# A change to a kernel

A Trainium2 kernel in Tile for eight cores. Each change is traced through the code before it is run; then its result is given, and at the end why.

## The inputs

From the reference program:

~~~python
kernel_name = 'mk_vit_tower_postln_d1_tok_img256_r4_fcc871'
~~~

The reference program's inputs, by name, type and shape, before any split over the cores:

~~~text
x: bfloat16 [8, 64, 128, 64]
L0_tok_W: bfloat16 [64, 1152]
L0_attn_Q: bfloat16 [8, 64, 64]
L0_attn_E: bfloat16 [8, 64, 64]
L0_ffn_Wr: bfloat16 [64, 8]
L0_ffn_br: bfloat16 [8]
L0_ffn_W1: bfloat16 [8, 64, 64]
L0_ffn_b1: bfloat16 [8, 64]
L0_ffn_g1: bfloat16 [8, 64]
L0_ffn_be1: bfloat16 [8, 64]
L0_ffn_m1: bfloat16 [8, 64]
L0_ffn_v1: bfloat16 [8, 64]
L0_ffn_W2: bfloat16 [8, 64, 64]
L0_ffn_b2: bfloat16 [8, 64]
L0_ffn_g2: bfloat16 [8, 64]
L0_ffn_be2: bfloat16 [8, 64]
L0_ffn_m2: bfloat16 [8, 64]
L0_ffn_v2: bfloat16 [8, 64]
L0_ffn_Wo: bfloat16 [8, 64, 64]
L0_ffn_bo: bfloat16 [8, 64]
~~~

## The kernel

This version passes the check below.

~~~python
import ml_dtypes
import numpy as np
from concourse import bass, mybir
from concourse.libnrt import PhysicalAddress, get_dma_mask_from_physical, logical_to_physical_core_id
BF = mybir.dt.bfloat16
F32 = mybir.dt.float32
AF = mybir.ActivationFunctionType
OP = mybir.AluOpType
ET = mybir.EngineType
AX = mybir.AxisListType
NARM = 512
LN_EPS = 1e-5
BN_EPS = 1e-3
def input_shard_spec():
    return {"x": (None, None, None, ("core_a", "core_b", "hbm"))}
def _consts():
    e64 = np.eye(64)
    half = np.arange(128) // 64
    same = (half[:, None] == half[None, :]).astype(np.float64)
    cen64 = e64 - 1.0 / 64
    f = np.concatenate([np.arange(9), np.arange(9)])
    p = np.arange(16)
    ang = 2 * np.pi * f[:, None] * p[None, :] / 16
    dft = np.where(np.arange(18)[:, None] < 9, np.cos(ang), -np.sin(ang)) / 4
    d4 = np.zeros((128, 64))
    for ob in range(4):
        d4[ob * 18 : ob * 18 + 18, ob * 16 : ob * 16 + 16] = dft
    ii = np.concatenate([e64, e64], axis=0)
    c1 = d4[:72]
    u = np.arange(128) % 64
    mask = (u[:, None] <= np.arange(64)[None, :]).astype(np.float64)
    em = np.zeros((128, 4, 8))
    for g in range(4):
        em[:64, g, 2 * g] = 1 / 64
        em[64:, g, 2 * g + 1] = 1 / 64
    cc = np.concatenate([cen64, cen64], 0)
    cm = np.zeros((128, 128))
    cm[:64, :64] = cen64
    cm[64:, 64:] = cen64
    c2 = np.concatenate([mask, cc / 2, same / 64, cc, em.reshape(128, 32), np.ones((128, 128)), cm], axis=1)
    mi = np.zeros((8, 128, 8, 128))
    for pid in range(8):
        mi[pid, :, :pid, :] = np.concatenate([ii, ii], 1)[:, None, :]
    b = lambda a: np.ascontiguousarray(a.astype(ml_dtypes.bfloat16))
    return b(c1), b(c2), b(mi.reshape(8, 128, 1024))
def kernel(tc, ins, outs):
    nc = tc.nc
    out = outs[0]
    G = [list(range(8))]
    c1_np, c2_np, mi_np = _consts()
    c1_d = nc.inline_tensor(c1_np, name="c_one")
    c2_d = nc.inline_tensor(c2_np, name="c_two")
    mi_d = nc.inline_tensor(mi_np, name="c_mi")
    with (
        tc.sbuf_pool(name="sb", bufs=1) as sb,
        tc.psum_pool(name="ps", bufs=8) as pp,
        tc.manual_schedule(engines={ET.PE, ET.DVE, ET.Activation, ET.SP}),
    ):
        cnt = [0]
        def T(shape, dt=BF, name=None):
            return sb.tile(shape, dt, name=name)
        def P(shape=(128, 512), dt=F32):
            cnt[0] += 1
            return pp.tile(list(shape), dt, name=f"ps{cnt[0]}", tag="ps")
        def mm(o, lhsT, rhs, start=True, stop=True, skip=True):
            return nc.tensor.matmul(o, lhsT=lhsT, rhs=rhs, start=start, stop=stop, skip_group_check=skip)
        def flat(ap):
            n = len(ap.shape) - 1
            names = " ".join("abcdef"[:n])
            return ap.rearrange(f"p {names} -> p ({names})")
        v, s, gps = nc.vector, nc.scalar, nc.gpsimd
        D, A = v.tensor_copy, s.copy
        H = [slice(0, 64), slice(64, 128)]
        w16 = T([72, 16, 64], name="w16")
        W = ins["L0_tok_W"].rearrange("(oo ob) (k c) -> (ob k) oo c", ob=4, k=18)
        xs = T([128, 4, 136, 8], name="xs")
        xin = ins["x"].rearrange("(b h) c t v -> b (h c) (t v)", h=2)
        d4 = T([72, 64], name="d4")
        qd = T([128, 8, 64], name="qd")
        q_in = ins["L0_attn_Q"].rearrange("h i j -> i h j")
        e_n = T([64, 8, 64], name="e_n")
        c2 = T([128, 608], name="c2")
        mi = T([128, 8, 128], name="mi")
        w1r = T([128, 8, 64], name="w1r")
        w1_in = ins["L0_ffn_W1"].rearrange("e d h -> d e h")
        w2b = T([128, 4, 128], name="w2b")
        w2_in = ins["L0_ffn_W2"].rearrange("(g e) h k -> e h g k", e=2)
        wo = T([128, 4, 64], name="wo")
        wr = T([128, 8], name="wr")
        br = T([1, 8], name="br")
        bo = T([128, 4, 64], name="bo")
        vec = T([8, 5, 128], name="vec")
        xl = lambda eng, b4: eng.dma_start(out=flat(xs[:, b4, 0:128, :]), in_=xin[b4])
        nc.sync.dma_start(out=w16[:], in_=W)
        s.dma_start(out=d4[:], in_=c1_d[:, :])
        xl(nc.sync, 0)
        xl(s, 1)
        xl(nc.sync, 2)
        xl(s, 3)
        s.preload_act_table_set("natural_log_exp_and_others")
        nc.sync.dma_start(out=vec[4:8, 4, :], in_=ins["L0_ffn_v2"].rearrange("(g e) h -> g (e h)", g=4))
        nc.sync.dma_start(out=qd[H[0]], in_=q_in)
        nc.sync.dma_start(out=qd[H[1]], in_=q_in)
        nc.sync.dma_start(out=c2[:], in_=c2_d[:, :])
        pid = nc.sync.partition_id()
        nc.sync.dma_start(out=mi[:].rearrange("p r m -> p (r m)"), in_=mi_d[bass.ds(pid, 1), :, :].rearrange("o p r -> (o p) r"))
        nc.sync.dma_start(out=e_n[:], in_=ins["L0_attn_E"].rearrange("h i j -> i h j"))
        one = T([128, 128], name="one")
        ident_t = T([128, 128], name="ident")
        dup_t = T([128, 2, 64], name="dup")
        gps.memset(one[:], 1.0)
        for h in range(2):
            gps.affine_select(dup_t[H[h]], one[H[h]].rearrange("p (a m) -> p a m", a=2), [[0, 2], [-1, 64]], OP.is_equal, 0.0, base=0, channel_multiplier=1)
        gps.affine_select(ident_t[:], one[:], [[-1, 128]], OP.is_equal, 0.0, base=0, channel_multiplier=1)
        dup, ident = flat(dup_t[:]), ident_t[:]
        dup_ii = dup_t[:, 0, :]
        mask, cen_h, ones, cen2 = c2[:, 0:64], c2[:, 64:128], c2[:, 128:256], c2[:, 256:320]
        emask = c2[:, 320:352].rearrange("p (g e) -> p g e", g=4)
        onesf = c2[:, 352:480]
        cenm = c2[:, 480:608].rearrange("p (h d) -> p h d", h=2)
        names = ["b1", "g1", "be1", "m1", "v1", "b2", "g2", "be2", "m2", "v2"]
        vl = lambda eng, i: eng.dma_start(out=vec[i // 5 * 4 : i // 5 * 4 + 4, i % 5, :], in_=ins["L0_ffn_" + names[i]].rearrange("(g e) h -> g (e h)", g=4))
        for i in (4, 1, 0, 3, 2, 5, 8, 7):
            vl(gps, i)
        vl(nc.sync, 6)
        evs = [T([128, 7, 256], name=f"ev2_{hf}") for hf in range(2)]
        warm = T([128, 128], name="warm")
        v.memset(warm[:], 0.0)
        eps_ln = T([128, 1], F32, name="eps_ln")
        v.memset(eps_ln[:], LN_EPS)
        eps_bn = T([128, 1], F32, name="eps_bn")
        v.memset(eps_bn[:], BN_EPS)
        v.memset(w2b[:], 0.0)
        g0b = T([128, 2, 2, 4, 2, 64], name="g0b")
        v.memset(g0b[:], 0.0)
        w1s = T([128, 2, 8, 64], name="w1s")
        v.memset(w1s[:], 0.0)
        nc.sync.dma_start(out=w1r[H[0]], in_=w1_in)
        nc.sync.dma_start(out=w1r[H[1]], in_=w1_in)
        nc.sync.dma_start(out=w2b[H[0], :, 0:64], in_=w2_in[0])
        nc.sync.dma_start(out=w2b[H[1], :, 64:128], in_=w2_in[1])
        nc.sync.dma_start(out=wo[:], in_=ins["L0_ffn_Wo"].rearrange("(g e) k d -> (e k) g d", e=2))
        def warmup(n, cols=512):
            wps = P()
            for _ in range(n):
                mm(wps[:, 0:cols], warm[:], warm[:, 0:1].to_broadcast([128, cols]))
        warmup(6)
        wt2 = T([128, 16, 16, 4], name="wt2")
        for ib in range(4):
            wp = P((128, 4, 64))
            for o in range(4):
                for d in range(2):
                    mm(wp[H[d], o, :], w16[:, ib * 4 + o, :], d4[:])
            (D if ib % 2 else A)(wt2[:, :, ib * 4 : ib * 4 + 4, :], wp[:].rearrange("c oo (ob p) -> c p oo ob", ob=4))
        warmup(1)
        z = T([128, 2, 4, 128], name="z")
        sn = T([128, 4, 2, 64], name="sn")
        st2 = T([128, 2, 4, 128], name="st2")
        def pad(b4):
            D(xs[:, b4, 128:136, :], xs[:, b4, 127:128, :].to_broadcast([128, 8, 8]))
        def conv(b4):
            zt = [P((128, 128)) for _ in range(2)]
            for q in range(8):
                for par in range(2):
                    p = 2 * q + par
                    for hf in range(2):
                        mm(zt[hf][H[par], :], flat(wt2[H[hf], p]), xs[H[hf], b4, p : p + 121 : 8, :].rearrange("p n v -> p v n"), start=q == 0, stop=q == 7)
            return zt
        def zevac(b4, zt):
            D(z[:, 0, b4, :], zt[0][:])
            A(z[:, 1, b4, :], zt[1][:])
        def dups(b4):
            dp = P((128, 2, 128))
            mm(dp[:], dup, z[:, :, b4, :])
            return dp
        def dups_evac(b4, dp, eng):
            eng(st2[:, :, b4, :], dp[:])
        def tokens(b4, sp):
            for hf in range(2):
                mm(sp[:, hf, b4 % 2], z[:, hf, b4, :], dup_ii, start=hf == 0 and b4 % 2 == 0)
        def tokens_evac(bp, sp):
            D(sn[:, 2 * bp : 2 * bp + 2].rearrange("p a h i -> p h a i"), sp[:])
        qs = T([128, 4, 2, 512], name="qs")
        def queries(bp, hq):
            qp = [P((128, 2, 256)) for _ in range(2)]
            for hf in range(2):
                for k in range(2):
                    hp = 2 * hq + k
                    mm(qp[hf][:, k], flat(qd[H[hf], 2 * hp : 2 * hp + 2, :]), flat(st2[H[hf], hf, 2 * bp : 2 * bp + 2, :]), start=k == 0)
            return qp
        def queries_evac(bp, hq, qp, engs):
            for hf in range(2):
                engs[hf](qs[:, 2 * hq : 2 * hq + 2, hf, bp * 256 : bp * 256 + 256], qp[hf][:])
        at = T([128, 2, 2, 2, 512], name="at")
        def scores(hf, bp):
            ab = [P((128, 2, 4, 64)) for _ in range(2)]
            for bb in range(2):
                for sub in range(2):
                    b4 = bp * 2 + bb
                    c0 = b4 * 128 + sub * 64
                    for h2 in range(2):
                        mm(ab[h2][H[sub], bb], st2[H[h2], hf, b4, sub * 64 : sub * 64 + 64], qs[H[h2], :, hf, c0 : c0 + 64], start=bb == 0)
            return ab
        def scores_evac(hf, bp, ab, pool):
            for h2 in range(2):
                dst = at[:, hf, bp, h2, :].rearrange("p (x t) -> p x t", t=64)
                mk = mask.unsqueeze(1).to_broadcast([128, 8, 64])
                if h2 == 1 and pool:
                    raw = T([128, 512], name=f"raw{hf}{bp}")
                    A(raw[:], flat(ab[h2][:]))
                    pool.tensor_tensor(dst, raw[:].rearrange("p (x t) -> p x t", t=64), mk, OP.mult)
                else:
                    v.tensor_tensor(dst, ab[h2][:].rearrange("p b h t -> p (b h) t"), mk, OP.mult)
        def scores_evac_split(hf, bp, ab):
            dst = [at[:, hf, bp, h2, :].rearrange("p (x t) -> p x t", t=64) for h2 in range(2)]
            mk = mask.unsqueeze(1).to_broadcast([128, 8, 64])
            raw = T([128, 512], name=f"raw{hf}{bp}")
            def second():
                v.tensor_tensor(dst[0], ab[0][:].rearrange("p b h t -> p (b h) t"), mk, OP.mult)
                v.tensor_tensor(dst[1], raw[:].rearrange("p (x t) -> p x t", t=64), mk, OP.mult)
            return lambda: A(raw[:], flat(ab[1][:])), second
        pad(0)
        zt0 = conv(0)
        pad(1)
        zt1 = conv(1)
        zevac(0, zt0)
        pad(2)
        zt2 = conv(2)
        zevac(1, zt1)
        dp0 = dups(0)
        dp1 = dups(1)
        pad(3)
        zt3 = conv(3)
        rsv = T([8, 128], F32, name="rsv")
        s.activation(rsv[:], vec[:, 4, :], AF.Ln, bias=eps_bn[0:8])
        s.activation(rsv[:], rsv[:], AF.Exp, scale=-0.5)
        dups_evac(0, dp0, D)
        dups_evac(1, dp1, A)
        zevac(2, zt2)
        sp0 = P((128, 2, 2, 64))
        tokens(0, sp0)
        tokens(1, sp0)
        dp2 = dups(2)
        sp1 = P((128, 2, 2, 64))
        tokens(2, sp1)
        zevac(3, zt3)
        q0 = queries(0, 0)
        tokens_evac(0, sp0)
        dups_evac(2, dp2, A)
        tokens(3, sp1)
        dp3 = dups(3)
        queries_evac(0, 0, q0, (A, A))
        tokens_evac(1, sp1)
        dups_evac(3, dp3, A)
        srow = T([8, 128], name="srow")
        v.tensor_tensor(srow[:], rsv[:], vec[:, 1, :], OP.mult)
        s_d = nc.dram_tensor("s_rows", [8, 128], BF)
        sbc = T([128, 2, 512], name="sbc")
        nc.sync.dma_start(out=s_d[:, :], in_=srow[:])
        nc.sync.dma_start(out=flat(sbc[:]), in_=s_d[:, :].rearrange("r h -> (r h)").unsqueeze(0).to_broadcast([128, 1024]))
        nc.sync.dma_start(out=wr[H[0], :], in_=ins["L0_ffn_Wr"][:, :])
        nc.sync.dma_start(out=wr[H[1], :], in_=ins["L0_ffn_Wr"][:, :])
        nc.sync.dma_start(out=br[:], in_=ins["L0_ffn_br"].rearrange("(o e) -> o e", o=1))
        for e in range(2):
            nc.sync.dma_start(out=bo[H[e]], in_=ins["L0_ffn_bo"].rearrange("(g e) d -> e g d", e=2)[e].unsqueeze(0).to_broadcast([64, 4, 64]))
        trow = T([8, 128], name="trow")
        tmp8 = T([8, 128], F32, name="tmp8")
        tv_ = T([128, 2, 4], F32, name="tv_")
        nt2 = T([128, 4], F32, name="nt2")
        gps.tensor_tensor(tmp8[:], vec[:, 0, :], vec[:, 3, :], OP.subtract)
        warmup(1, 256)
        gp = P((128, 4, 64))
        for b4 in range(4):
            for hf in range(2):
                mm(gp[H[hf], b4, :], sn[:, b4, hf, :], sn[:, b4, hf, :], start=b4 == 0)
        gc = T([128, 256], name="gc")
        D(gc[:], flat(gp[:]))
        q1 = queries(0, 1)
        queries_evac(0, 1, q1, (D, A))
        every = T([128, 8, 256], name="every")
        with tc.collective(replica_groups=G, shared_outs=[every[:]], sems=1, stream="gram") as cc:
            (recv,) = cc.sems
            cc.remote_dma_broadcast_einops(every[:], gc[:], remote_sem=recv, repeat="R p f -> S p R f")
            cc.wait_inc(recv, 16, acquire=[every[:]])
        gps.tensor_tensor(tmp8[:], tmp8[:], srow[:], OP.mult)
        gps.tensor_tensor(trow[:], tmp8[:], vec[:, 2, :], OP.add)
        q0 = queries(1, 0)
        q1 = queries(1, 1)
        ab00 = scores(0, 0)
        ab10 = scores(1, 0)
        queries_evac(1, 0, q0, (D, A))
        queries_evac(1, 1, q1, (D, A))
        ept = P((128, 264))
        ep = ept[:, 0:256].rearrange("p (h k) -> p h k", h=4)
        for hp in range(4):
            for h2 in range(2):
                mm(ep[H[h2], hp], e_n[:, 2 * hp + h2, :], cen2[0:64, :], start=hp == 0)
        mm(ept[:, 256:264], trow[:], ident[0:8, 0:8], start=False)
        gs = P((128, 2, 4, 64))
        for hf in range(2):
            for b4 in range(4):
                for h2 in range(2):
                    mm(gs[H[h2], hf, b4], sn[0:64, b4, hf, :], sn[0:64, b4, hf, :], start=b4 == 0 and hf == 0)
        ab01 = scores(0, 1)
        scores_evac(0, 0, ab00, gps)
        pf = [P((128, 4, 64)) for _ in range(2)]
        for r in range(8):
            for hf in range(2):
                mm(flat(pf[hf][:]), mi[H[hf], r, :], every[H[hf], r, :], start=r == 0, stop=r == 7)
        scores_evac(1, 0, ab10, v)
        ab11 = scores(1, 1)
        scores_evac(0, 1, ab01, gps)
        ab11a, ab11d = scores_evac_split(1, 1, ab11)
        og = T([128, 2, 256], name="og")
        A(flat(og[:]), flat(gs[:]))
        epair = T([128, 4, 64], name="epair")
        A(flat(tv_[:]), ept[:, 256:264])
        gps.tensor_scalar_mul(nt2[:], tv_[:, 1, :], -1.0)
        A(epair[:], ep)
        for k in range(2):
            if k == 1:
                ab11a()
            for h2 in range(2):
                A(g0b[H[h2], 0, k, :, h2, :], pf[k][H[h2]])
                v.tensor_tensor(g0b[H[h2], 1, 1 - k, :, h2, :], pf[1 - k][H[h2]], og[H[h2], 1 - k, :].rearrange("p (b j) -> p b j", b=4), OP.add)
        ab11d()
        wom = T([128, 4], F32, name="wom")
        bom = T([128, 4], F32, name="bom")
        woc = T([128, 4, 64], name="woc")
        rb = T([128, 4, 64], name="rb")
        rc = T([128, 4, 64], name="rc")
        def centre_a():
            v.tensor_reduce(wom[:], wo[:], AX.X, OP.add)
        def centre_b():
            v.tensor_reduce(bom[:], bo[:], AX.X, OP.add)
        def centre_c():
            v.scalar_tensor_tensor(woc[:], wom[:].unsqueeze(2).to_broadcast([128, 4, 64]), -1.0 / 64, wo[:], OP.mult, OP.add)
            v.scalar_tensor_tensor(rb[:], bom[:].unsqueeze(2).to_broadcast([128, 4, 64]), -1.0 / 64, bo[:], OP.mult, OP.add)
            v.scalar_tensor_tensor(rc[:], tv_[:, 1, :].unsqueeze(2).to_broadcast([128, 4, 64]), 64.0, woc[:], OP.mult, OP.mult)
            v.tensor_tensor(rc[:], rc[:], rb[:], OP.add)
        wr8 = T([128, 8], name="wr8")
        w2s = T([128, 4, 128], name="w2s")
        cvec = T([8, 2, 64], name="cvec")
        def ffn_params_c():
            cv = P((8, 2, 64))
            for hf in range(2):
                for g in range(4):
                    mm(cv[:, hf], emask[:, g, :], (rc if g in ((0, 1) if hf == 0 else (1, 3)) else rb)[:, g, :], start=hf == 0 and g == 0, stop=g == 3)
            return lambda: D(cvec[:], cv[:])
        for hf in range(2):
            gps.tensor_tensor(flat(w1s[H[hf], hf]), sbc[H[hf], 0, :], flat(w1r[H[hf]]), OP.mult)
        gps.tensor_tensor(flat(w2s[:]), sbc[:, 1, :], flat(w2b[:]), OP.mult)
        bt = T([128, 4, 2, 512], name="bt")
        h1 = T([128, 512], name="h1")
        def b_local(bp, hf):
            bk = [P((128, 2, 4, 64)) for _ in range(2)]
            for bb in range(2):
                for sub in range(2):
                    for h2 in range(2):
                        mm(bk[sub][H[h2], bb], sn[H[sub], bp * 2 + bb, hf, :], at[H[sub], hf, bp, h2, bb * 256 : bb * 256 + 256], start=bb == 0, stop=False)
            return bk
        def b_prefix(bp, hf, bk, sub):
            for bb in range(2):
                b4 = bp * 2 + bb
                c0 = b4 * 128 + sub * 64
                mm(bk[sub][:, bb], flat(g0b[:, sub, hf, b4]), qs[:, :, hf, c0 : c0 + 64], start=False)
        def b_evac(bp, hf, bk, sub, eng=None):
            dst = bt[:, :, hf, :].rearrange("p hp (b sb t) -> p sb b hp t", sb=2, b=4)[:, sub, bp * 2 : bp * 2 + 2]
            (eng or (A if sub == 0 else D))(dst, bk[sub][:])
        b0 = b_local(0, 0)
        b1 = b_local(0, 1)
        b_prefix(0, 0, b0, 0)
        b_evac(0, 0, b0, 0)
        b_prefix(0, 1, b1, 1)
        b_evac(0, 1, b1, 1, A)
        b_prefix(0, 0, b0, 1)
        b_evac(0, 0, b0, 1)
        b_prefix(0, 1, b1, 0)
        b_evac(0, 1, b1, 0)
        centre_a()
        def yproj(bp):
            c0 = bp * 256
            yp = P((128, 256))
            for hf in range(2):
                mm(yp[H[hf], :], cen_h, flat(st2[:, hf, bp * 2 : bp * 2 + 2, :]), start=True, stop=False)
            for hp in range(4):
                for hf in range(2):
                    mm(yp[H[hf], :], epair[:, hp, :], bt[:, hp, hf, c0 : c0 + 256], start=False, stop=hp == 3)
            return yp
        lnt = [[T([128, 256], dt, name=f"{n}{bp}") for n, dt in (("sq", BF), ("lv", F32), ("rs", F32))] for bp in range(2)]
        def ln_a(bp, yp):
            sq, lv, rs = lnt[bp]
            s.activation(sq[:], yp[:], AF.Square)
        def ln_m(bp):
            sq, lv, rs = lnt[bp]
            vp1 = P((128, 256))
            mm(vp1[:], ones, sq[:])
            return vp1
        def ln_b0(bp, vp1):
            sq, lv, rs = lnt[bp]
            s.activation(lv[:], vp1[:], AF.Ln, bias=eps_ln[:])
            s.activation(rs[:], lv[:], AF.Exp, scale=-0.5)
        def ln_b1(bp, yp):
            sq, lv, rs = lnt[bp]
            v.tensor_tensor(h1[:, bp * 256 : bp * 256 + 256], yp[:], rs[:], OP.mult)
        b0 = b_local(1, 0)
        b1 = b_local(1, 1)
        for hf, bk in ((0, b0), (1, b1)):
            for sub in (1, 0):
                b_prefix(1, hf, bk, sub)
                b_evac(1, hf, bk, sub)
        y0 = yproj(0)
        ln_a(0, y0)
        centre_b()
        centre_c()
        s.mul(wr8[:], wr[:], 0.125)
        y1 = yproj(1)
        ln_a(1, y1)
        vp0 = ln_m(0)
        vp1 = ln_m(1)
        ln_b0(0, vp0)
        ln_b1(0, y0)
        ln_b0(1, vp1)
        warmup(1)
        ffn_params_c()()
        ln_b1(1, y1)
        a1 = T([128, 2, 4, 512], name="a1")
        h2t = T([128, 2, 4, 512], name="h2t")
        def layer1(g, hf, eng):
            zp = P()
            mm(zp[:], flat(w1s[:, hf, 2 * g : 2 * g + 2, :]), h1[:])
            def evac():
                b1 = tv_[:, 0, g : g + 1]
                if eng is A:
                    s.activation(a1[:, hf, g, :], zp[:], AF.Relu, bias=b1)
                else:
                    v.tensor_scalar(a1[:, hf, g, :], zp[:], b1, 0.0, OP.add, OP.max)
            return evac
        def layer2(g, hf, alloc=P):
            zp = alloc()
            mm(zp[:], w2s[:, g, :], a1[:, hf, g, :])
            return zp
        t4 = lambda ap: ap.rearrange("p (b t) -> p b t", b=4)
        wb = lambda g: wbc[:, g, :].unsqueeze(1).to_broadcast([128, 4, 128])
        h2r = T([128, 2, 2, 512], name="h2r")
        def l2_relu(g, hf, zp):
            s.activation(h2r[:, hf, int(g != 2), :], zp[:], AF.Relu, bias=tv_[:, 1, g : g + 1])
        def l2_mul(g, hf, eng=v):
            eng.tensor_tensor(t4(h2t[:, hf, g, :]), t4(h2r[:, hf, int(g != 2), :]), wb(g), OP.mult)
        def l2_max(g, hf, zp):
            v.scalar_tensor_tensor(t4(h2t[:, hf, g, :]), t4(zp[:]), nt2[:, g : g + 1], wb(g), OP.max, OP.mult)
        def oproj_c(hf, yp):
            for l in range(4):
                for b in range(4):
                    nc.tensor.matmul(yp[b * 32 : b * 32 + 32, l * 64 : l * 64 + 64], lhsT=wtl[:, l, :], rhs=cvec[:, hf], start=l == 0, stop=False, skip_group_check=True, tile_position=(0, b * 32))
        def oproj_h(hf, yp):
            for l in range(4):
                mm(yp[:, l * 64 : l * 64 + 64], h1[:].rearrange("p (m l) -> p l m", l=4)[:, l, :], cenm[:, hf, :], start=False, stop=False)
        def oproj(hf, yp, gs_, last=False):
            for g in gs_:
                for l in range(4):
                    mm(yp[:, l * 64 : l * 64 + 64], h2t[:, hf, g, :].rearrange("p (m l) -> p l m", l=4)[:, l, :], woc[:, g, :], start=False, stop=last and g == gs_[-1])
        t64 = lambda ap: ap.rearrange("p (l d) -> p l d", l=4)
        l2t = [(T([128, 256], name=f"sq2_{hf}"), T([128, 4], F32, name=f"vs{hf}"), T([128, 4], F32, name=f"rs2_{hf}"), T([128, 256], name=f"o{hf}")) for hf in range(2)]
        def ln2_a0(hf, yp):
            sq, vs, rs, o = l2t[hf]
            s.activation(sq[:], yp[:], AF.Square)
        def ln2_a1(hf, yp):
            sq, vs, rs, o = l2t[hf]
            v.tensor_reduce(vs[:], t64(sq[:]), AX.X, OP.add)
        def ln2_b0(hf, yp):
            sq, vs, rs, o = l2t[hf]
            s.activation(vs[:], vs[:], AF.Ln, bias=eps_ln[:], scale=1.0 / 64)
            s.activation(rs[:], vs[:], AF.Exp, scale=-0.5)
        def ln2_b1(hf, yp):
            sq, vs, rs, o = l2t[hf]
            v.tensor_tensor(t64(o[:]), t64(yp[:]), rs[:].unsqueeze(2).to_broadcast([128, 4, 64]), OP.mult)
        gathered = []
        def phys(arm, rank):
            base = arm.logical - arm.logical % 8
            return logical_to_physical_core_id(base + rank, arm.node_id_4, trn_type="TRN2")
        def gather(hf):
            ev2 = evs[hf]
            o = l2t[hf][3]
            with tc.collective(replica_groups=G, shared_outs=[ev2[:]], sems=1, stream=f"out{hf}") as cc:
                (recv,) = cc.sems
                for arm in tc.SwitchCoreId([ET.Pool], n=NARM):
                    r = arm.logical % 8
                    dst = phys(arm, 0)
                    pa = PhysicalAddress.from_phys(dst, node_id=arm.node_id_4)
                    if r:
                        cc.remote_dma(
                            ev2[:, r - 1, :],
                            o[:],
                            remote_sem=recv,
                            pid=pa.pnc,
                            routing_id=pa.rid,
                            dma_engine_mask=get_dma_mask_from_physical(arm.pa.phys, dst),
                        )
                    else:
                        cc.wait_entry_barrier(synchronizes=[ev2[:]])
                        total = sum(bin(get_dma_mask_from_physical(phys(arm, k), dst)).count("1") for k in range(1, 8))
                        cc.wait_inc(recv, total, acquire=[ev2[:]])
            gathered.append(ev2)
        def half(k, pair, eng):
            zp = P((128, 2, 256))
            for i, (g, hf) in enumerate(pair):
                mm(zp[:, i], flat(w1s[:, hf, 2 * g : 2 * g + 2, :]), h1[:, k * 256 : k * 256 + 256], start=i == 0)
            def evac(i):
                g, hf = pair[i]
                dst, b1 = a1[:, hf, g, k * 256 : k * 256 + 256], tv_[:, 0, g : g + 1]
                if eng is A:
                    s.activation(dst, zp[:, i], AF.Relu, bias=b1)
                else:
                    v.tensor_scalar(dst, zp[:, i], b1, 0.0, OP.add, OP.max)
            return evac
        pair0, pair1 = ((3, 0), (2, 0)), ((1, 0), (0, 0))
        f0 = half(0, pair0, A)
        f0(0)
        f0(1)
        f1 = half(0, pair1, D)
        f1(0)
        lg = P((128, 8))
        mm(lg[:], onesf[0:1, :], br[:], start=True, stop=False)
        for b4 in range(4):
            mm(lg[:], h1[:, b4 * 128 : b4 * 128 + 128], wr8[:], start=False, stop=b4 == 3)
        nmx = T([128, 1], F32, name="nmx")
        v.tensor_reduce(nmx[:], lg[:], AX.X, OP.max, negate=True)
        f1(1)
        ex = T([128, 8], F32, name="ex")
        es = T([128, 1], F32, name="es")
        s.activation(ex[:], lg[:], AF.Exp, bias=nmx[:], accum_out=es[:])
        f0 = half(1, pair0, A)
        f1 = half(1, pair1, D)
        e01 = layer1(0, 1, A)
        e31 = layer1(3, 1, D)
        f0(0)
        f0(1)
        wx = T([128, 8], name="wx")
        ri = T([128, 1], F32, name="ri")
        v.reciprocal(ri[:], es[:])
        v.tensor_scalar(wx[:], ex[:], ri[:], None, OP.mult)
        f1(0)
        f1(1)
        e01()
        wtp = P((8, 4, 32))
        mm(wtp[:], wx[:], ident.rearrange("p (t l) -> p l t", l=4))
        wbp = P((128, 4, 128))
        for g in range(4):
            for e in range(2):
                mm(wbp[H[e], g, :], wx[:, 2 * g + e : 2 * g + e + 1].to_broadcast([128, 64]), ident, start=g == 0)
        z30 = layer2(3, 0)
        wtl = T([8, 4, 32], name="wtl")
        A(wtl[:], wtp[:])
        l2_relu(3, 0, z30)
        wbc = T([128, 4, 128], name="wbc")
        D(wbc[:], wbp[:])
        e31()
        z10 = layer2(1, 0)
        z20 = layer2(2, 0)
        l2_relu(2, 0, z20)
        e11 = layer1(1, 1, A)
        e11()
        z00 = layer2(0, 0)
        l2_mul(3, 0, gps)
        l2_mul(2, 0, gps)
        l2_max(1, 0, z10)
        e21 = layer1(2, 1, A)
        e21()
        z01 = layer2(0, 1)
        l2_max(0, 0, z00)
        l2_relu(0, 1, z01)
        yo0 = P((128, 256))
        oproj_c(0, yo0)
        oproj_h(0, yo0)
        z11 = layer2(1, 1)
        l2_max(1, 1, z11)
        z31 = layer2(3, 1)
        l2_max(3, 1, z31)
        z21 = layer2(2, 1)
        l2_relu(2, 1, z21)
        l2_mul(0, 1, gps)
        oproj(0, yo0, (1, 0, 3, 2), True)
        yo1 = P((128, 256))
        oproj_c(1, yo1)
        oproj_h(1, yo1)
        ln2_a0(0, yo0)
        ln2_a1(0, yo0)
        l2_mul(2, 1)
        oproj(1, yo1, (1, 3, 0, 2), True)
        ln2_b0(0, yo0)
        ln2_b1(0, yo0)
        gather(0)
        ln2_a0(1, yo1)
        ln2_a1(1, yo1)
        ln2_b0(1, yo1)
        ln2_b1(1, yo1)
        gather(1)
        ov = out.rearrange("(b f) (r th l) d -> f b th r (l d)", f=2, r=8, l=4)
        for arm in tc.SwitchCoreId([ET.SP], n=NARM):
            if arm.logical % 8 == 0:
                for hf in range(2):
                    for b in range(4):
                        nc.sync.dma_start(out=ov[hf, b, :, 0], in_=l2t[hf][3][b * 32 : b * 32 + 32, :])
                for hf in range(2):
                    for b in range(4):
                        nc.sync.dma_start(out=ov[hf, b, :, 1:8], in_=gathered[hf][b * 32 : b * 32 + 32, :, :])
~~~

## The check

Each version is built for the chip and then run in the instruction-level simulator with its race detector on. The run must end, and the outputs must be finite and agree with the reference within bounds. A version can fail by a data race, a semaphore race, a deadlock, NaN or inf, wrong values, a read of memory that it has not written, or a refusal by the build. The simulator fills memory that was never written with NaN and refuses most reads of bytes that still belong to an earlier tile. Tile gives a tile its slot at its first write; tiles of one tag take their slots in the order in which the code first writes them, while other ready work may be reordered; a deadlock over slots is found when the kernel is built.

## Change 1, to the kernel above

~~~diff
--- before.py
+++ after.py
@@ -597,11 +597,11 @@
         ln2_b1(1, yo1)
         gather(1)
         ov = out.rearrange("(b f) (r th l) d -> f b th r (l d)", f=2, r=8, l=4)
-        for arm in tc.SwitchCoreId([ET.SP], n=NARM):
+        queues = (nc.sync, nc.scalar)
+        for arm in tc.SwitchCoreId([ET.SP, ET.Activation], n=NARM):
             if arm.logical % 8 == 0:
                 for hf in range(2):
-                    for b in range(4):
-                        nc.sync.dma_start(out=ov[hf, b, :, 0], in_=l2t[hf][3][b * 32 : b * 32 + 32, :])
+                    queues[hf].dma_start(out=ov[hf, :, :, 0], in_=l2t[hf][3][:].rearrange("(b t) f -> b t f", b=4))
                 for hf in range(2):
                     for b in range(4):
-                        nc.sync.dma_start(out=ov[hf, b, :, 1:8], in_=gathered[hf][b * 32 : b * 32 + 32, :, :])
+                        queues[b % 2].dma_start(out=ov[hf, b, :, 1:8], in_=gathered[hf][b * 32 : b * 32 + 32, :, :])
~~~

### Trace

1. Hunk by hunk.
   - `queues = (nc.sync, nc.scalar)` adds a tuple of issuing engines. It adds no tile, tag or PSUM bank.
   - The final `SwitchCoreId` now covers `ET.SP` and `ET.Activation`.
   - The eight local stores, one per (hf, b), become two, one per hf. The source is `l2t[hf][3][:]` viewed as `(b t) f -> b t f`; the destination is `ov[hf, :, :, 0]`.
   - The eight gathered stores keep their indices. Even b issues from SP and odd b from ACT.

2. Engine legality. `manual_schedule` names both SP and Activation, and `s.dma_start(out=d4[:], ...)` already issues a DMA from ACT. The Trainium skill's DMA page makes SP and ACT both HWDGE issuers for plain copies. `o` is a bf16 tile and the dtype pair is unchanged, so no cast is introduced. This closes.

3. Could the two queues lose the ordering that one queue gave? The destinations are disjoint: local stores write r = 0 and gathered stores write r = 1..7, with hf and b separating the rest. No store reads another store's output, so completion order between queues does not matter. Each store needs only its source. `o{hf}` is written by `v.tensor_tensor(t64(o[:]), ...)` and `ev2` is acquired by `cc.wait_inc(recv, total, acquire=[ev2[:]])`. Tile derives waits per consumer engine, so ACT receives its own.

4. Could ACT block something that Pool or SP needs? ACT's last compute is `ln2_b0(1, yo1)`, ahead of the new arm in code order. `ln2_b1(1)` on DVE and `gather(1)` on Pool need nothing later from ACT. Core 0's ACT waits on `recv` through Pool, and the remote cores send without waiting on core 0's stores. There is no cycle. On ranks 1 to 7 the arm body is empty.

5. Shapes of the local store. `ov` is `f b th r (l d)`. With l = 4 and d = 64 the last dim is 256, and th = 32 matches the old source of 32 partitions. `ov[hf, :, :, 0]` is therefore [4, 32, 256], and the source view is [4, 32, 256]. The element counts agree, 32768 each. At hf = 0, b = 0, t = 5 the intended source is partition 5; at b = 3, t = 31 it is partition 127. As a flat view the pairing equals the old loop.

6. Is that source view legal on the SBUF side? `o` has a row of 256 bf16 elements, 512 B per partition. The view's steps are 32 rows for b, one row for t and one element for f. So dim 0 steps 32 partitions with count 4, and the non-leading dim t steps a whole partition with count 32. The Trainium skill's DMA page says such a pattern builds and runs but mis-addresses: the partition comes from dim 0 only, and later steps apply inside that partition's row.

7. Can the two leading dims fold back into one? In the source alone, 32 × one row equals the b step, so b and t together cover 128 consecutive partitions. The destination cannot merge: its t step is 256 elements, while its b step skips two batch entries of 1024 × 64 elements, 131072, against 32 × 256 = 8192. No printed line folds the source separately or splits the DMA by b.

8. Following it with numbers. Take hf = 0, b = 0. At t = 0 the bytes are partition 0, offsets 0 to 511 of `o0`, which is correct. At t = 1 the read starts 512 B later in partition 0, already past `o0`. At t = 31 it starts 15872 B on. For b = 3 the same happens from partition 96. Only 4 of the 128 rows come from the tile; the other 124 come from bytes of other tiles or free space. hf = 1 repeats it with `o1`. Tile's dependencies are on `o`, so nothing vouches for those bytes.

9. Do the gathered stores share this? `gathered[hf][b * 32 : b * 32 + 32, :, :]` starts at one partition, steps one row in dim 0 over 32 partitions, and keeps r and f inside the row. That closes.

10. Weighing. Queue split, waits and destinations hold. The riskiest new access is the three-dim view of `o`. By the addressing rule, it leaves its tile on core 0 in every schedule. The expected first sign is an access past the tile or onto unwritten bytes. Had those bytes all been written, wrong values would be the sign instead. The reservation is that a simulator indexing the view flat would read exactly the old rows and pass; the printed code does not settle that. The forecast is an out-of-tile read.

Verdict before the run: it reads memory that it has not written, or goes out of bounds (chance of passing: 42 in 100).

### Result

The version read memory that it had not written, or went out of bounds.

~~~text
concourse.bass_interp.WorkerFailure: Worker process crashed during simulation: 1 (exit code 1)
Worker 1 raised ValueError: o0_720: access pattern [[8192, 4], [1, 8192]] at element offset 0, with 2-byte elements, spans bytes [0, 16384) of each partition, counted from the tensor's first byte there, but the tensor's bytes there are [0, 512). On trn2 a run past the end does not wrap into the next partition: it lands on whatever is allocated after the tensor in the same one. Keep the access inside the tensor, or allocate one tensor that covers the whole range
~~~

## Trying a fix

Steps 6 to 8 found this fault. In the message, `[[8192, 4], [1, 8192]]` is the `(b t) f -> b t f` view of `o0` with t folded into f: 32 × 256 = 8192 elements, 16384 bytes, against the 512 bytes of a row.

~~~diff
--- before.py
+++ after.py
@@ -602,5 +602,6 @@
             if arm.logical % 8 == 0:
                 for hf in range(2):
-                    queues[hf].dma_start(out=ov[hf, :, :, 0], in_=l2t[hf][3][:].rearrange("(b t) f -> b t f", b=4))
+                    for b in range(4):
+                        queues[hf].dma_start(out=ov[hf, b, :, 0], in_=l2t[hf][3][b * 32 : b * 32 + 32, :])
                 for hf in range(2):
                     for b in range(4):
~~~

Each local store now takes 32 partitions through dim 0 and 256 elements inside the row, so it stays in `o0` or `o1`, and its destination is as before the change. The split over SP and ACT remains. It raises the local stores from two to eight and leaves untested the arm on two engines, with both queues waiting for the acquired buffers. Destinations are disjoint and no wait cycle is visible, so a pass is likely. Chance of passing: 86 in 100.

The patched version passed the check.

The run confirms that with eight local stores, each over one slice of 32 partitions, the check passes with the stores split over SP and ACT; the patched version was not run on a chip. The patch cures the fault. It gives up the merge of the eight local stores into two. The gathered stores already slice 32 partitions and need no mending.

## Why change 1 failed

The rule that decides is stated by the message and by the Trainium skill's page on DMA: the partition comes from dim 0 only, and later steps stay inside that partition's row. Before the change, the slice `[b * 32 : b * 32 + 32, :]` put all its partitions in dim 0.

A chip would be harmed (not run): by the same rule such a DMA builds and runs but mis-addresses, so rows 1 to 31 of each batch block would hold foreign bytes.

The trace in hindsight. The forecast was right. Step 6 decided it by giving the partition to dim 0 alone, and step 8 carried it to numbers that hold.

Step 4 is false in "Core 0's ACT waits on `recv` through Pool": by default `cc.wait_inc` executes nothing, and it is the reads of `ev2` named in `acquire=` that wait for the count, here those of the gathered stores on SP and ACT. The absence of a cycle still stands.

Step 10's doubt, that a flat-indexing simulator might pass the old rows, is settled: the message bounds the run per partition. Step 10 is also wrong that wrong values would be the sign had those bytes all been written: the message refuses the access because it leaves the tensor's own bytes, and does not depend on whether the bytes past them were written. The patched version, which keeps both queues, supports steps 2, 3 and 9 in the simulator.

To carry over. When several per-block DMAs of an SBUF tile are merged into one, check that no dim after the first of the SBUF view steps whole partitions (a destination walked through a DGE shape register is exempt); do any such blocking with separate DMAs, as the patch does, or on the DRAM side.
